# A change to a kernel

A Trainium2 kernel in raw Bass. Each change is traced through the code before it is run; then its result is given, and at the end why.

## The inputs

The reference program's inputs, by name, type and shape:

~~~text
x: float32 [32, 128, 128]
ctx_1024: float32 [32, 128, 128]
mask_BxS2_if1: int32 [32, 128]
mask_BxS2_ik1: int32 [32, 128]
L0_xattn_W0: float32 [128, 128]
L0_xattn_W1: float32 [128, 128]
L0_ffn_router_w: float32 [8, 128]
L0_ffn_w1: float32 [8, 512, 128]
L0_ffn_b1: float32 [8, 512]
L0_ffn_w2: float32 [8, 128, 512]
L0_ffn_b2: float32 [8, 128]
L1_xattn_Wq: float32 [128, 128]
L1_xattn_bq: float32 [128]
L1_xattn_Wk: float32 [128, 128]
L1_xattn_bk: float32 [128]
L1_xattn_Wv: float32 [128, 128]
L1_xattn_bv: float32 [128]
L1_xattn_Wp: float32 [128, 128]
L1_xattn_bp: float32 [128]
L1_ffn_router_w: float32 [8, 128]
L1_ffn_router_b: float32 [8]
L1_ffn_W: float32 [8, 128, 256]
L1_ffn_V: float32 [8, 128, 256]
L1_ffn_W_out: float32 [8, 256, 128]
L2_xattn_ln1_w: float32 [128]
L2_xattn_ln1_b: float32 [128]
L2_xattn_ln2_w: float32 [128]
L2_xattn_ln2_b: float32 [128]
L2_xattn_Wq: float32 [128, 1024]
L2_xattn_Wkv: float32 [128, 2048]
L2_xattn_Wo: float32 [1024, 128]
L2_ffn_gate_w: float32 [128, 8]
L2_ffn_gate_up_w: float32 [8, 128, 512]
L2_ffn_down_w: float32 [8, 256, 128]
L3_xattn_Wq_w: float32 [128, 128]
L3_xattn_Wq_b: float32 [128]
L3_xattn_Wk_w: float32 [128, 128]
L3_xattn_Wk_b: float32 [128]
L3_ffn_gate_w: float32 [128, 8]
L3_ffn_w1: float32 [8, 128, 512]
L3_ffn_b1: float32 [8, 512]
L3_ffn_w2: float32 [8, 512, 128]
L3_ffn_b2: float32 [8, 128]
~~~

## The kernel

This version passes the check below. Parts that the changes do not touch are left out, as marked.

~~~python
from contextlib import ExitStack
import itertools
import concourse.bass as bass
from concourse import mybir
import numpy as np
ALU = mybir.AluOpType
ACT = mybir.ActivationFunctionType
AX = mybir.AxisListType
F32 = mybir.dt.float32
BF16 = mybir.dt.bfloat16
I32 = mybir.dt.int32
U32 = mybir.dt.uint32
F32R = mybir.dt.float32r
F16 = mybir.dt.float16
P = 128
B = 32
G = 4
NG = B // G
E = 8
# ... lines 20 to 46 left out
    def __init__(self, counter, names, behind=0):
        self.base, self.names = counter.value + behind, names
        self.counter, self.seen = counter, 0
# ... lines 50 to 53 left out
    def at(self, turn, name):
        return turn * len(self.names) + (self.base + self.names.index(name) + 1)
    def close(self, turns):
        assert self.names == [] or (self.seen and self.seen % len(self.names) == 0), (self.seen, len(self.names))
        self.counter.value = self.base + turns * len(self.names)
# ... lines 59 to 61 left out
    def link(self, ins=None):
        self.eng.drain()
class Counter:
    def __init__(self, sem):
        self.sem, self.value = sem, 0
# ... lines 67 to 73 left out
        self.PE, self.ACT, self.DVE, self.POOL = (Steps(c, n, k) for c, n, k in zip(counters, (pe, act, dve, pool), behind))
# ... lines 75 to 77 left out
def build(nc, A, out):
    with ExitStack() as top:
# ... lines 80 to 87 left out
        def counter(name):
            return Counter(top.enter_context(nc.semaphore(name)))
        ps = top.enter_context(nc.psum_tensor("psum_banks", [P, 8, 512], F32))
        bank = [ps[:, i, :] for i in range(8)]
        X = sb("x_rows", [P, B, P])
# ... lines 93 to 106 left out
        ident = sb("ident", [P, P])
# ... lines 108 to 112 left out
        router = sb("router", [P, 4, E])
# ... lines 114 to 116 left out
        MX = sb("top_logits", [P, B, E])
        IX = sb("top_experts", [P, B, E])
        LG = sb("logits", [P, B, E])
# ... lines 120 to 160 left out
        act_done = counter("act_done")
        dve_done = counter("dve_done")
        pool_done = counter("pool_done")
# ... lines 164 to 195 left out
        latents_normed = counter("latents_normed")
        context_normed = counter("context_normed")
        latents_turned = counter("latents_turned")
        context_turned = counter("context_turned")
# ... lines 200 to 205 stand in the diff
        sums_turned = counter("sums_turned")
        sums_added = counter("sums_added")
        tail_stored = counter("tail_stored")
        tail_turned_made = counter("tail_turned_made")
        tail_kept = counter("tail_kept")
        logits_made = counter("logits_made")
        logits_read = counter("logits_read")
        y_turned = counter("y_turned")
        y_hi = counter("y_hi")
        y_kept = counter("y_kept")
        y_added = counter("y_added")
        pads_made = counter("pads_made")
        pads_stored = counter("pads_stored")
        hot_made = counter("hot_made")
        places_made = counter("places_made")
        places_read = counter("places_read")
# ... lines 222 to 241 left out
        def flat(ap):
            return ap.rearrange("p a d -> p (a d)")
# ... lines 244 to 253 left out
        with ExitStack() as ph:
            block = ph.enter_context(nc.Block())
            @block.sync
            def _(sp):
# ... lines 258 to 262 left out
                sp.dma_start(router[:, 0, :], A["L0_ffn_router_w"].rearrange("e h -> h e"), allow_slow_non_contiguous=True).then_inc(first_weights.sem, 16)
            @block.gpsimd
            def _(pool):
                for c in stream_counters:
                    pool.drain().then_inc(c[3].sem, 1)
                pool.memset(ident[:, :], 0.0).then_inc(pool_done.sem, 1)
                pool.wait_ge(pool_done.sem, 1)
# ... lines 270 to 277 left out
                pool.iota(row_number[:, :], [[P, B]], base=0, channel_multiplier=1, allow_small_or_imprecise_dtypes=True).then_inc(pool_done.sem, 1)
                pool.wait_ge(pool_done.sem, 2)
                pool.affine_select(out=tri[:, :], in_=tri[:, :], compare_op=ALU.is_gt, fill=0.0, base=0,
                                   pattern=[[1, P]], channel_multiplier=-1)
                for base, sign in ((0, 1), (7, -1)):
                    pool.affine_select(out=blocks[:, 0:P].rearrange("p (h c) -> p h c", c=8), in_=blocks[:, 0:P].rearrange("p (h c) -> p h c", c=8),
                                       compare_op=ALU.is_ge, fill=0.0, base=base, pattern=[[-8 * sign, 16], [0, 8]], channel_multiplier=sign)
                    pool.affine_select(out=blocks[:, P:P + 16], in_=blocks[:, P:P + 16], compare_op=ALU.is_ge, fill=0.0, base=base,
                                       pattern=[[-8 * sign, 16]], channel_multiplier=sign).then_inc(pool_done.sem, 1)
                    pool.wait_ge(pool_done.sem, 3 if sign == 1 else 4)
# ... lines 288 to 307 left out
        dve_done.value, pool_done.value = 1, 4
# ... lines 309 to 359 left out
        rows_loaded.value, weights_b.value = 16, 32
# ... lines 361 to 397 left out
        def norm_rows(dve, ch, i, tail, st, src, dst, signal, free=None):
# ... lines 399 to 435 left out
        def combine(dve, ch, g, layer):
            slots = CHOICES[layer]
            for k in range(slots):
                for j in range(G):
                    t = g * G + j
                    xt = flat(X[:, bass.ds(t, 1), :])
# ... lines 442 to 446 left out
        def tile_in(t):
            return lambda j: t[:, j, :]
# ... lines 449 to 455 left out
        def tail_norms(dve, ch, i, SS, st, T, taken=False):
# ... lines 457 to 464 left out
        def tail_dve(dve, ch, g, i, S, tl, logits_bank, hot=None):
            dve.wait_ge(S.pe.sem, S.PE.at(i, "logits"))
            lg, mx = (group(LG, g), group(MX, g)) if isinstance(g, int) else (tl["lg"], tl["mx"])
# ... lines 468 to 491 left out
            pe.wait_ge(S.act.sem, S.ACT.at(i, "tail_turned"))
# ... lines 493 to 522 left out
        def turn_group(pe, bank_, src):
            for j in range(G):
                ins = pe.transpose(bank_[:, j * P:(j + 1) * P], src(j), ident[:, :])
            return ins
        N = W * G
# ... lines 528 to 575 left out
        def count_group(pe, out_, chosen):
            def columns(hot, first, last):
                return hot[:, first:last, :].rearrange("p t e -> p (t e)")
            for k, hot in enumerate(chosen):
                pe.matmul(out_[:, 0:G * E], tri[:, :], columns(hot, 0, G), start=(k == 0), stop=True, skip_group_check=True)
                for d in range(1, G):
                    pe.matmul(out_[:, d * E:G * E], ones[:, :], columns(hot, 0, G - d), start=False, stop=True, skip_group_check=True)
                for j in range(G):
                    ins = pe.matmul(out_[:, G * E:(G + 1) * E], ones[:, :], columns(hot, j, j + 1), start=False, stop=True, skip_group_check=True)
            return ins
        def spread_first(pool, SS, i, w):
            pool.wait_ge(SS[w].act.sem, SS[w].ACT.at(i, "tail_kept"))
# ... lines 588 to 598 left out
        def attention_0():
            with ExitStack() as ph:
                SS = streams(pe=["turn_ctx", "keys"] + [f"{n}{h}" for h in range(2) for n in ("turn_u", "scores", "turn_p", "mixed")],
                             act=["ctx_turned", "keys_kept"] + [f"{n}{h}" for h in range(2) for n in ("u_turned", "exp", "p_turned")],
                             dve=["u_normed", "max0", "u_new", "max1"], pool=["x_and_u"])
                T = []
# ... lines 605 to 613 left out
                FIRST = streams(pe=["kv_in", "kv"], act=["ctx_kept", "k_exp"], dve=["k_less", "v_scaled", "kv_masked"], tail=False, behind=SS)
# ... lines 615 to 941 left out
        HEADS, HD = 16, 64
# ... lines 943 to 956 left out
        QUARTERS = 4
# ... lines 958 to 1164 left out
        def experts(layer):
# ... lines 1166 to 1178 left out
            with ExitStack() as ph:
# ... lines 1180 to 1309 left out
                def _(act):
# ... lines 1311 to 1329 left out
                    if fixed:
                        for whole, parts in HEAD_PARTS:
                            for n in range(QUARTERS):
                                own = slice(n * HEADS // QUARTERS, (n + 1) * HEADS // QUARTERS)
# ... lines 1334 to 1336 left out
                def _(dve):
# ... lines 1338 to 1344 left out
                    def step(k, u):
# ... lines 1346 to 1364 left out
                        if fixed and exists(k):
                            if k < QUARTERS * len(HEAD_PARTS):
                                whole, parts = HEAD_PARTS[k // QUARTERS]
                                n = k % QUARTERS
                                own = slice(n * HEADS // QUARTERS, (n + 1) * HEADS // QUARTERS)
# ... lines 1370 to 1472 left out
        def attention_1(layer_before):
            assert layer_before in SCATTERED
            with ExitStack() as ph:
                SS = streams(pe=["turn_u", "q", "turn_q", "out", "turn_o", "proj"],
                             act=["u_turned", "q_exp", "q_turned", "o_turned"],
                             dve=["u_normed", "q_less", "o"])
                T = []
# ... lines 1480 to 1570 left out
                def _(pe):
# ... lines 1572 to 1582 left out
                    def body(w, i, S, t):
# ... lines 1584 to 1602 left out
                        biased(A_, 3, tile_in(t["uT"]), wsmall[:, 5, :]).then_inc(S.pe.sem, S.PE.tick("proj"))
# ... lines 1604 to 1615 left out
        def attention_2(layer_before):
            assert layer_before in SCATTERED
            with ExitStack() as ph:
                ycopy = sb_in(ph, "y_turned_copy", [P, 4, P])
                yrows = sb_in(ph, "y_rows", [P, 4, 4 * P], F32R)
# ... lines 1621 to 1625 left out
                out_sums = carve(flat(Y1[:, :, :]), 20 * P + 2 * G * (P + 1), [P, 2 * P])
# ... lines 1627 to 1630 left out
                latents = sb_in(ph, "latents_normed", [P, G, P])
                context = sb_in(ph, "context_normed", [P, G, P])
                tails = [carve(flat(Y1[:, :, :]), 20 * P + k * G * (P + 1), [P, G, P + 1]) for k in range(2)]
                last_tails = [carve(flat(XN[:, :, :]), k * G * (P + 1), [P, G, P + 1]) for k in range(2)]
                tail_turned = sb_in(ph, "tail_turned2", [P, G, P])
# ... lines 1636 to 1639 left out
                lg, mx, ix = sb_in(ph, "lg2", [P, G, E]), sb_in(ph, "mx2", [P, G, E]), sb_in(ph, "ix2", [P, G, E], U32)
                lg_f = flat(LG[:, :, :])
                hot = lg_f[:, 0:2 * G * E].rearrange("p (k j e) -> p k j e", k=2, e=E)
                both = lg_f[:, 64:80].bitcast(BF16)
                ends = lg_f[:, 176:184]
                place = lg_f[:, 184:216].rearrange("p (j e) -> p j e", e=E)
# ... lines 1646 to 1650 left out
                UNITS = 4 * B
                PAIRS = B // 2
                CYCLE = 16
                FIRST, LAST = -3, UNITS + 1
                STEPS = LAST - FIRST + 1
                S_BANKS, T_BANK, Z_BANK, Q_BANK, Y_BANK = (0, 2), 4, 5, 6, 7
                PEs = Steps(pe_done, ["probs_turned_0", "scores", "queries", "probs_turned_1", "mixed", "out"])
                ACs = Steps(act_done, ["probs_hi_0", "mixed_hi", "queries_hi", "probs_hi_1", "exp"])
                D = Steps(dve_done, ["probs_lo_0", "inverse", "mixed_kept", "max", "queries_lo", "probs_lo_1"])
# ... lines 1660 to 1663 left out
                def _(sp):
# ... lines 1665 to 1678 left out
                    sp.wait_ge(rows_spread.sem, 16 * 2 * G * NG)
                    load_first_tiles(sp, 2)
                def at(S, m, name):
                    return S.at(m - FIRST, name)
                def there(n):
                    return not isinstance(n, int) or 0 <= n < UNITS
                def norm_there(i):
                    return not isinstance(i, int) or 0 <= i < NG - 1
                def tail_there(i):
                    return not isinstance(i, int) or 1 <= i < NG
                def spread_there(i):
# ... lines 1690 to 1695 stand in the diff
                    return last_spots if isinstance(n, int) and n == NG - 1 else spots
                def signal(eng, S, sem, name, ins):
                    (ins or eng.drain()).then_inc(sem.sem, S.tick(name))
                def all_steps(step):
                    def run(eng):
                        for m in range(FIRST, 2 * CYCLE):
                            step(eng, m // CYCLE, m % CYCLE)
                        with eng.Fori(2, NG - 1) as i:
# ... lines 1704 to 1714 left out
                def _(pool):
                    def copy(p, s, half):
                        def own(parts):
                            return parts.rearrange("p (r h q) -> p r h q", r=2, h=2)[:, :, half, :]
                        y = KVT[:, bass.ds(p * 2, 2), half * P:(half + 1) * P]
                        hi, lo = yparts[:, 2 * s, :], yparts[:, 2 * s + 1, :]
                        pool.tensor_copy(own(hi), y)
                        pool.tensor_copy(own(flat(ycopy[:, :, :])), y)
                        pool.drain()
                        pool.tensor_tensor(own(lo), y, own(hi.bitcast(F32)), ALU.subtract).then_inc(pool_done.sem, 1)
                    def norm_context(n):
# ... lines 1726 to 1731 left out
                        ins.then_inc(context_normed.sem, 1)
# ... lines 1733 to 1739 left out
                    def scale_rows(n, half, dst):
                        at_, own = bass.ds(n * G, G), slice(half * G, (half + 1) * G)
                        pool.tensor_copy(group_scale[:, 3 + half, :], scale_of[:, half, at_])
                        pool.drain()
                        pool.tensor_tensor(dst[:, :, :], X[:, at_, :], row_mv[:, own, 0:1].to_broadcast([P, G, P]), ALU.subtract)
                        pool.drain()
                        return pool.tensor_tensor(dst[:, :, :], dst[:, :, :], group_scale[:, 3 + half, :].unsqueeze(2).to_broadcast([P, G, P]), ALU.mult)
                    def norm_part(n, c):
                        if c in (1, 2):
                            if c == 1:
                                pool.wait_ge(pairs_staged.sem, n * 16 + 16)
                            elif not isinstance(n, int):
                                pool.wait_ge(positions_made.sem, n - 2)
                            ins = add_pairs(n, c - 1)
                            if c == 2:
                                ins.then_inc(pairs_combined.sem, 1)
                            else:
                                pool.drain()
                        if c == 5:
                            if not (isinstance(n, int) and n == 0):
                                pool.wait_ge(context_turned.sem, n)
                            norm_context(n)
                        if c == 9:
                            pool.wait_ge(scales_made.sem, n + 1)
                            if not (isinstance(n, int) and n == 0):
                                pool.wait_ge(latents_turned.sem, n)
                            scale_rows(n, 0, latents).then_inc(latents_normed.sem, 1)
                    def tail_part(n, c):
                        if c == 10:
                            pool.wait_ge(scales_made.sem, n + 3)
                            if not (isinstance(n, int) and n == 0):
                                pool.wait_ge(rows_spread.sem, n * (16 * 2 * G))
                            scale_rows(n, 1, tails[0][:, :, 0:P]).then_inc(tail_ready.sem, 1)
# ... lines 1773 to 1778 stand in the diff
                    SPREAD = {3: (0, 1), 4: (2,), 6: (3, 4), 7: (5, 6), 8: (7,)}
                    def step(eng, i, c):
                        p, s, u, m = place_of(i, c)
                        ins = None
                        if there(m + 1):
                            k = (u + 1) % 2
                            pool.wait_ge(dve_done.sem, at(D, m, "inverse"))
                            ins = pool.tensor_tensor(probs[:, k, :, :], probs[:, k, :, :], rinv[:, k, :].unsqueeze(2).to_broadcast([P, 4, 256]), ALU.mult)
                        signal(pool, SCALED, probs_scaled, "scaled", ins)
                        if norm_there(i):
                            norm_part(i + 1, c)
                        if tail_there(i):
                            tail_part(i - 1, c)
                        if spread_there(i) and not (isinstance(i, int) and i == NG) and c in SPREAD:
# ... lines 1793 to 1799 stand in the diff
                    norm_context(0)
                    pool.wait_ge(turned_kept.sem, 2)
                    copy(0, 0, 0)
                    copy(0, 0, 1)
                    all_steps(step)(pool)
                    spread(NG - 2, range(2 * G))
                    spread(NG - 1, range(2 * G))
                def pe_step(pe, i, c):
# ... lines 1808 to 1812 left out
                    def turn_probs(c):
                        if not there(m):
                            return None
                        for h in range(4):
                            ins = pe.transpose(bank[T_BANK][:, h * P:(h + 1) * P], probs[:, par, h, c * P:(c + 1) * P], ident[:, :])
                        return ins
                    if isinstance(m, int) and m == FIRST:
                        pe.wait_ge(dve_done.sem, D.base)
                    else:
                        pe.wait_ge(dve_done.sem, at(D, m - 1, "probs_lo_1"))
# ... lines 1823 to 1828 stand in the diff
                            for h in range(2):
                                for k, (q, y) in enumerate(PARTS):
# ... lines 1831 to 1848 stand in the diff
                            pe.wait_ge(pool_done.sem, p3 * 2 + (pool_done.value + 2))
                        for h in range(2):
                            for k, (w, y) in enumerate(PARTS):
                                latents_of = yparts[:, 2 * s3 + y, :].rearrange("p (r h q) -> p r h q", r=2, h=2)[:, :, 1, :]
                                ins = pe.matmul(bank[Q_BANK][:, h * 256:(h + 1) * 256].rearrange("p (r q) -> p r q", r=2), wqk_parts[w][:, 2 * u3 + h, :], latents_of,
                                                start=(k == 0), stop=(k == 2))
                    signal(pe, PEs, pe_done, "queries", ins)
                    if there(m):
                        pe.wait_ge(dve_done.sem, at(D, m, "probs_lo_0"))
                    signal(pe, PEs, pe_done, "probs_turned_1", turn_probs(1))
                    ins = None
                    if there(m - 1):
                        pe.wait_ge(dve_done.sem, at(D, m, "mixed_kept"))
                        for r in range(2):
                            for k in range(2):
                                for n, (y, x) in enumerate(PARTS):
                                    ins = pe.matmul(bank[Z_BANK][:, r * 256:(r + 1) * 256], yrows[:, 2 * s1 + y, (2 * r + k) * P:(2 * r + k + 1) * P],
# ... lines 1866 to 1868 left out
                    if there(m - 2):
                        pe.wait_ge(dve_done.sem, at(D, m, "mixed_kept"))
                        if u0 == 0 and not (isinstance(p0, int) and p0 == 0):
                            pe.wait_ge(y_added.sem, p0 + y_added.value)
                        for h in range(2):
                            for k, (w, x) in enumerate(PARTS):
                                rows_of_head = mixed[x][:, par, :].rearrange("p (r h q) -> p r h q", r=2, h=2)[:, :, h, :]
# ... lines 1876 to 1911 stand in the diff
                    act.activation(KVT[:, bass.ds(n * G, G), dst:dst + P], bank[bank_][:, :].rearrange("p (j d) -> p j d", d=P), ACT.Identity,
                                   scale=cols[:, at_:at_ + 1], bias=cols[:, at_ + 1:at_ + 2]).then_inc(turned_kept.sem, 1)
                def roots(act, own, which):
                    act.wait_ge(spread_known.sem, spread_known.value + which)
# ... lines 1916 to 1926 stand in the diff
                    def keep(n, made, bank_, dst, name):
                        ins = None
                        if there(n):
                            act.wait_ge(pe_done.sem, at(PEs, m, made))
# ... lines 1931 to 1950 stand in the diff
                    if there(m + 2):
                        act.wait_ge(dve_done.sem, at(D, m, "max"))
                        for h in range(4):
# ... lines 1954 to 1966 stand in the diff
                    ch.link(ins)
                def aggregate(dve, ch, halves):
# ... lines 1969 to 1980 left out
                def keep_scales(dve, ch, *groups):
                    for half, n in enumerate(groups):
                        if n is not None:
# ... lines 1984 to 1994 stand in the diff
                    if c == 13:
                        for j in range(G):
                            ins = dve.max_index(ix[:, j, :], mx[:, j, :], lg[:, j, :])
                        ch.link(ins)
                    if c == 14:
                        dve.tensor_copy(flat(group(MX, n)), flat(mx[:, :, :]))
                        for k in range(2):
                            dve.tensor_scalar(rows_of(n)[k].bitcast(U32)[:, :, P], row_number[:, bass.ds(n * G, G)], 2.0, float(k), ALU.mult, ALU.add)
# ... lines 2003 to 2012 stand in the diff
                    dve.tensor_copy(to[:, :, :], spot_f[:, :, :]).then_inc(positions_made.sem, 1)
                def mix(dve, ch):
# ... lines 2015 to 2019 left out
                def side_work(dve, ch, i, c):
                    if c == 3 and norm_there(i):
# ... lines 2022 to 2039 left out
                def dve_step(dve, ch, i, c):
                    p, s, u, m = place_of(i, c)
                    par = u % 2
                    def keep_rest(n, hi_made, bank_, hi, lo, name):
                        ins = None
                        if there(n):
                            dve.wait_ge(act_done.sem, at(ACs, m, hi_made))
# ... lines 2047 to 2052 left out
                    if there(m + 1):
                        k = (u + 1) % 2
                        dve.wait_ge(act_done.sem, at(ACs, m - 1, "exp"))
                        ins = dve.reciprocal(rinv[:, k, :], sums[:, k, :])
                    signal(dve, D, dve_done, "inverse", ins)
                    keep_rest(m - 2, "mixed_hi", Z_BANK, mixed[0][:, par, :], mixed[1][:, par, :], "mixed_kept")
                    ins = None
                    if there(m + 2):
# ... lines 2061 to 2073 stand in the diff
                    pe.wait_ge(context_normed.sem, 1)
                    turn_group(pe, bank[Q_BANK], tile_in(context)).then_inc(context_turned.sem, 1)
                    pe.wait_ge(latents_normed.sem, 1)
# ... lines 2077 to 2091 stand in the diff
                    keep_turned(act, 0, Q_BANK, context_turned, 0, 2)
                    roots(act, slice(0, 2 * G), 1)
# ... lines 2094 to 2100 stand in the diff
                @block.vector
                def _(dve):
                    ch = Chain(dve)
                    dve.tensor_scalar(region, iota8[:, :], float(REGION), None, ALU.mult)
                    ch.link(dve.memset(row_mv[:, :, :], 1.0))
                    ch.link(dve.tensor_copy(ends, region))
                    dve.wait_ge(pairs_staged.sem, 16)
                    for k in range(2):
                        for j in range(G):
                            xt = x_tile(0)(j)
                            ins = dve.scalar_tensor_tensor(xt, staged[:, j, k, :], WT[:, k, j:j + 1], xt, ALU.mult, ALU.add)
                        ch.link()
                    dve.sem_inc(pairs_combined.sem, 1)
# ... lines 2114 to 2118 left out
                    for j in range(G):
                        ins = dve.tensor_scalar(latents[:, j, :], x_tile(0)(j), row_mv[:, j, 0:1], row_rstd[:, j:j + 1], ALU.subtract, ALU.mult)
                    ins.then_inc(latents_normed.sem, 1)
# ... lines 2122 to 2128 stand in the diff
                    dve.tensor_scalar(row_work[:, 0, G:2 * G], row_mv[:, G:2 * G, 1], EPS, -0.5, ALU.add, ALU.mult).then_inc(spread_known.sem, 1)
                    dve.wait_ge(roots_made.sem, roots_made.value + 2)
                    refine(dve, ch, 1)
                    for k in range(2):
                        for j in range(G):
# ... lines 2134 to 2141 stand in the diff
                    tile_tables(dve, ch, TILES_TOP2, ends, region, marks, scratch)
                    ch.link()
                    dve.tensor_tensor(scratch[:, 0, 0:B], MX[:, :, 1], MX[:, :, 0], ALU.subtract).then_inc(leads_made.sem, 1)
                    mix(dve, ch)
                for c in (spread_known, roots_made):
                    c.value += 2
                tables_made.value += 1
# ... lines 2149 to 2156 stand in the diff
            with ExitStack() as ph:
                SS = streams(pe=["k", "turn_u", "q", "scores", "turn_p", "mixed"],
                             act=["k_kept", "u_turned", "q_kept", "exp", "p_turned"], dve=["u_normed", "max"])
                T = []
# ... lines 2161 to 2170 left out
                place = sb_in(ph, "place3", [P, N, E])
                ends, region = sb_in(ph, "ends3", [P, E]), sb_in(ph, "region3", [P, E])
# ... lines 2173 to 2189 left out
                def _(pool):
                    for i in range(TURNS):
                        for w in range(W):
                            pool.wait_ge(SS[w].act.sem, SS[w].ACT.at(i, "tail_kept"))
                            pool.wait_ge(positions_made.sem, NG + i * W + w + 1)
# ... lines 2195 to 2197 left out
                def _(pe):
                    def body(w, i, S, t):
# ... lines 2200 to 2204 left out
                        turn_group(pe, B_, tile_in(t["u"])).then_inc(S.pe.sem, S.PE.tick("turn_u"))
# ... lines 2206 to 2215 left out
                        pe.wait_ge(S.act.sem, S.ACT.at(i, "exp"))
                        turn_group(pe, B_, tile_in(t["probs"])).then_inc(S.pe.sem, S.PE.tick("turn_p"))
# ... lines 2218 to 2224 left out
                    def counted(i, w):
                        pe.wait_ge(SS[w].dve.sem, SS[w].DVE.at(i, "logits_kept"))
                        count_group(pe, T[w]["B"], [hot[:, w * G:(w + 1) * G, :]]).then_inc(places_made.sem, 1)
# ... lines 2228 to 2233 left out
                def _(act):
                    def body(w, i, S, t):
# ... lines 2236 to 2242 left out
                        act.copy(flat(t["uT"][:, :, :]), B_[:, :]).then_inc(S.act.sem, S.ACT.tick("u_turned"))
# ... lines 2244 to 2250 left out
                        ins.then_inc(S.act.sem, S.ACT.tick("exp"))
# ... lines 2252 to 2263 left out
                def _(dve):
                    ch = Chain(dve)
                    def body(w, i, S, t):
# ... lines 2267 to 2271 left out
                        dve.wait_ge(S.act.sem, S.ACT.at(i, "exp"))
# ... lines 2273 to 2275 left out
                        for j in range(G):
                            xt = x_tile(g)(j)
# ... lines 2278 to 2281 left out
                    def placed(i, w):
                        own, B_ = slice(w * G, (w + 1) * G), T[w]["B"]
# ... lines 2284 to 2339 left out
~~~

## The check

Each version is built for the chip and then run in the instruction-level simulator with its race detector on. The run must end, and the outputs must be finite and agree with the reference within bounds. A version can fail by a data race, a semaphore race, a deadlock, NaN or inf, wrong values, a read of memory that it has not written, or a refusal by the build. The simulator fills memory that was never written with NaN and refuses most reads of bytes that still belong to an earlier tile.

## Change 1, to the kernel above

~~~diff
--- before.py
+++ after.py
@@ -200,6 +200,7 @@
         turned_kept = counter("turned_kept")
         scales_made = counter("scales_made")
         tail_ready = counter("tail_ready")
+        tail_copied = counter("tail_copied")
         ctx_put_away = counter("ctx_put_away")
         ctx_back = counter("ctx_back")
         parts_hi = counter("head_parts_hi")
@@ -1690,6 +1691,12 @@
                     return not isinstance(i, int) or 2 <= i <= NG
                 def sums_there(i, c):
                     return not isinstance(i, int) or 0 <= i * 2 + (0 if c == 3 else 1) - 1 < PAIRS - 1
+                def next_pair_there(m, u):
+                    return there(m + 8 - u)
+                def side_bank(u):
+                    return S_BANKS[1 - u % 2]
+                def rows_bank(u):
+                    return S_BANKS[1 - u % 2] + 1
                 def rows_of(n):
                     return last_tails if isinstance(n, int) and n == NG - 1 else tails
                 def spots_of(n):
@@ -1773,6 +1780,8 @@
                     def spread(n, which):
                         if which[0] == 0 and isinstance(n, int):
                             pool.wait_ge(positions_made.sem, n + 1)
+                        if which[0] == 0 and not (isinstance(n, int) and n == NG - 1):
+                            pool.wait_ge(tail_copied.sem, n + 1)
                         for x in which:
                             k, j = x // G, x % G
                             pool.indirect_dma_start(xb, bass.IndirectOffsetOnAxis(ap=spots_of(n)[:, k, j:j + 1], axis=0), rows_of(n)[k][:, j, :], None).then_inc(rows_spread.sem, 16)
@@ -1793,7 +1802,7 @@
                             spread(i - 2, SPREAD[c])
                         if u in (0, 4) and there(m) and not (isinstance(p, int) and p + 1 >= PAIRS):
                             if u == 0:
-                                pool.wait_ge(y_turned.sem, p + (y_turned.value + 1))
+                                pool.wait_ge(y_turned.sem, p * 2 + (y_turned.value + 2))
                             if c >= 8:
                                 pool.wait_ge(turned_kept.sem, i * 2 + (3 if u == 0 else 4))
                             copy(p + 1, 1 - s, u // 4)
@@ -1823,6 +1832,20 @@
                     if there(m):
                         pe.wait_ge(probs_scaled.sem, at(SCALED, m - 1, "scaled"))
                     signal(pe, PEs, pe_done, "probs_turned_0", turn_probs(0))
+                    if c in (7, 11) and norm_there(i):
+                        pe.wait_ge(turned_kept.sem, i * 2 + (3 if c == 7 else 4))
+                    if c == 12 and tail_there(i):
+                        pe.wait_ge(tail_kept.sem, i)
+                    if c == 13 and tail_there(i):
+                        pe.wait_ge(logits_read.sem, i)
+                    if c == 0 and spread_there(i) and there(m + 2):
+                        pe.wait_ge(places_read.sem, i - 1)
+                    if c in (4, 15) and sums_there(i, c - 1):
+                        pe.wait_ge(sums_added.sem, i * 2 + (0 if c == 4 else 1))
+                    if u == 6 and there(m + 2):
+                        pe.wait_ge(y_kept.sem, p * 2 + (y_kept.value + 3))
+                    if u == 0 and there(m):
+                        pe.wait_ge(y_kept.sem, p * 2 + (y_kept.value + 2))
                     ins = None
                     if there(m + 2):
                         for r in range(2):
@@ -1831,18 +1854,30 @@
                                     ins = pe.matmul(bank[S_BANKS[par] + r][:, h * 256:(h + 1) * 256], queries[q][:, h, r, :], yparts[:, 2 * s2 + y, r * 256:(r + 1) * 256],
                                                     start=(k == 0), stop=(k == 2))
                     signal(pe, PEs, pe_done, "scores", ins)
-                    if u == 6 and there(m + 2):
-                        pe.wait_ge(y_kept.sem, p + (y_kept.value + 2))
-                    if c in (7, 11) and norm_there(i):
-                        pe.wait_ge(turned_kept.sem, i * 2 + (3 if c == 7 else 4))
+                    if (c in (6, 10) and norm_there(i)) or (c in (11, 12, 15) and tail_there(i)) or (u in (5, 7) and next_pair_there(m, u)) or (c in (3, 14) and sums_there(i, c)):
+                        if not (isinstance(m, int) and m == FIRST):
+                            pe.wait_ge(act_done.sem, at(ACs, m - 1, "exp"))
+                    if u in (5, 7) and next_pair_there(m, u):
+                        r = (u - 5) // 2
+                        for k in range(2):
+                            ins = pe.transpose(bank[rows_bank(u)][:, k * P:(k + 1) * P], ycopy[:, 2 * r + k, :], ident[:, :])
+                        ins.then_inc(y_turned.sem, 1)
+                    if c == 6 and norm_there(i):
+                        pe.wait_ge(context_normed.sem, i + 2)
+                        turn_group(pe, bank[side_bank(u)], tile_in(context)).then_inc(context_turned.sem, 1)
+                    if c == 10 and norm_there(i):
+                        pe.wait_ge(latents_normed.sem, i + 2)
+                        turn_group(pe, bank[side_bank(u)], tile_in(latents)).then_inc(latents_turned.sem, 1)
+                    if c == 11 and tail_there(i):
+                        pe.wait_ge(tail_ready.sem, i)
+                        turn_group(pe, bank[side_bank(u)], tile_in(tails[0][:, :, 0:P])).then_inc(tail_turned_made.sem, 1)
                     if c == 12 and tail_there(i):
-                        pe.wait_ge(tail_kept.sem, i)
-                    if c == 13 and tail_there(i):
-                        pe.wait_ge(logits_read.sem, i)
-                    if c == 0 and spread_there(i) and there(m + 3):
-                        pe.wait_ge(places_read.sem, i - 1)
-                    if c in (4, 15) and sums_there(i, c - 1):
-                        pe.wait_ge(sums_added.sem, i * 2 + (0 if c == 4 else 1))
+                        tail_logits(pe, side_bank(u))
+                    if c == 15 and tail_there(i):
+                        pe.wait_ge(hot_made.sem, i)
+                        count_rows(pe, side_bank(u))
+                    if c in (3, 14) and sums_there(i, c):
+                        turn_sums(pe, i * 2 + (0 if c == 3 else 1), side_bank(u))
                     ins = None
                     if there(m + 3):
                         if u3 == 0:
@@ -1876,36 +1911,16 @@
                                 ins = pe.matmul(bank[Y_BANK][:, 0:2 * P].rearrange("p (r q) -> p r q", r=2), wvo_parts[w][:, 2 * u0 + h, :], rows_of_head,
                                                 start=(u0 == 0 and h == 0 and k == 0), stop=(u0 == 7 and h == 1 and k == 2), skip_group_check=True)
                     signal(pe, PEs, pe_done, "out", ins)
-                    if (c in (6, 10) and norm_there(i)) or (c in (11, 12, 15) and tail_there(i)) or (u == 5 and there(m + 3)) or (c in (3, 14) and sums_there(i, c)):
-                        pe.wait_ge(dve_done.sem, at(D, m, "queries_lo"))
-                    if u == 5 and there(m + 3):
-                        turn_group(pe, bank[Q_BANK], tile_in(ycopy)).then_inc(y_turned.sem, 1)
-                    if c in (3, 14) and sums_there(i, c):
-                        turn_sums(pe, i * 2 + (0 if c == 3 else 1))
-                    if c == 6 and norm_there(i):
-                        pe.wait_ge(context_normed.sem, i + 2)
-                        turn_group(pe, bank[Q_BANK], tile_in(context)).then_inc(context_turned.sem, 1)
-                    if c == 10 and norm_there(i):
-                        pe.wait_ge(latents_normed.sem, i + 2)
-                        turn_group(pe, bank[Q_BANK], tile_in(latents)).then_inc(latents_turned.sem, 1)
-                    if c == 11 and tail_there(i):
-                        pe.wait_ge(tail_ready.sem, i)
-                        turn_group(pe, bank[Q_BANK], tile_in(tails[0][:, :, 0:P])).then_inc(tail_turned_made.sem, 1)
-                    if c == 12 and tail_there(i):
-                        tail_logits(pe)
-                    if c == 15 and tail_there(i):
-                        pe.wait_ge(hot_made.sem, i)
-                        count_rows(pe)
-                def turn_sums(pe, pairs):
+                def turn_sums(pe, pairs, bank_):
                     pe.wait_ge(y_added.sem, pairs + y_added.value)
                     for r in range(2):
-                        ins = pe.transpose(bank[Q_BANK][:, r * P:(r + 1) * P], out_sums[:, r * P:(r + 1) * P], ident[:, :])
+                        ins = pe.transpose(bank[bank_][:, r * P:(r + 1) * P], out_sums[:, r * P:(r + 1) * P], ident[:, :])
                     ins.then_inc(sums_turned.sem, 1)
-                def count_rows(pe):
-                    count_group(pe, bank[Q_BANK], [both.rearrange("p (t e) -> p t e", e=E)]).then_inc(places_made.sem, 1)
-                def tail_logits(pe):
+                def count_rows(pe, bank_):
+                    count_group(pe, bank[bank_], [both.rearrange("p (t e) -> p t e", e=E)]).then_inc(places_made.sem, 1)
+                def tail_logits(pe, bank_):
                     for j in range(G):
-                        ins = pe.matmul(bank[Q_BANK][:, j * E:(j + 1) * E], tail_turned[:, j, :], router[:, 2, :], start=True, stop=True)
+                        ins = pe.matmul(bank[bank_][:, j * E:(j + 1) * E], tail_turned[:, j, :], router[:, 2, :], start=True, stop=True)
                     ins.then_inc(logits_made.sem, 1)
                 def keep_turned(act, n, bank_, src, dst, at_):
                     act.wait_ge(src.sem, n + 1)
@@ -1916,11 +1931,9 @@
                     act.activation(row_work[:, 2, own], row_work[:, 0, own], ACT.Ln, scale=-2.0)
                     act.drain()
                     act.activation(row_rstd[:, own], row_work[:, 2, own], ACT.Exp, scale=-0.5).then_inc(roots_made.sem, 1)
-                def keep_tail(act, n):
+                def keep_tail(act, n, bank_):
                     act.wait_ge(tail_turned_made.sem, n + 1)
-                    if not (isinstance(n, int) and n == NG - 1):
-                        act.copy(tails[1][:, :, 0:P], tails[0][:, :, 0:P])
-                    act.copy(flat(tail_turned[:, :, :]), bank[Q_BANK][:, :]).then_inc(tail_kept.sem, 1)
+                    act.copy(flat(tail_turned[:, :, :]), bank[bank_][:, :]).then_inc(tail_kept.sem, 1)
                 def act_step(act, i, c):
                     p, s, u, m = place_of(i, c)
                     par = u % 2
@@ -1931,20 +1944,21 @@
                             ins = act.copy(dst, bank[bank_][:, :])
                         signal(act, ACs, act_done, name, ins)
                     keep(m, "probs_turned_0", T_BANK, probsT[0][:, par, 0, :], "probs_hi_0")
-                    if c == 7 and norm_there(i):
-                        keep_turned(act, i + 1, Q_BANK, context_turned, 0, 2)
-                    if c == 11 and norm_there(i):
-                        keep_turned(act, i + 1, Q_BANK, latents_turned, P, 4)
-                    if c == 12 and tail_there(i):
-                        keep_tail(act, i - 1)
                     ins = None
                     if there(m - 2):
                         act.wait_ge(pe_done.sem, at(PEs, m - 1, "mixed"))
                         ins = act.copy(mixed[0][:, par, :], bank[Z_BANK][:, :])
                     signal(act, ACs, act_done, "mixed_hi", ins)
-                    if u == 6 and there(m + 2):
-                        act.wait_ge(y_turned.sem, p + (y_turned.value + 2))
-                        act.copy(yrows[:, 2 * (1 - s), :], bank[Q_BANK][:, :]).then_inc(y_hi.sem, 1)
+                    if u in (5, 7) and next_pair_there(m, u):
+                        r = (u - 5) // 2
+                        act.wait_ge(y_turned.sem, p * 2 + (y_turned.value + 3 + r))
+                        act.copy(yrows[:, 2 * (1 - s), r * 256:(r + 1) * 256], bank[rows_bank(u)][:, 0:256]).then_inc(y_hi.sem, 1)
+                    if c == 6 and norm_there(i):
+                        keep_turned(act, i + 1, side_bank(u), context_turned, 0, 2)
+                    if c == 10 and norm_there(i):
+                        keep_turned(act, i + 1, side_bank(u), latents_turned, P, 4)
+                    if c == 11 and tail_there(i):
+                        keep_tail(act, i - 1, side_bank(u))
                     keep(m + 3, "queries", Q_BANK, queries[0][:, :, :, :].rearrange("p h r q -> p (h r q)"), "queries_hi")
                     keep(m, "probs_turned_1", T_BANK, probsT[0][:, par, 1, :], "probs_hi_1")
                     ins = None
@@ -1954,13 +1968,15 @@
                             ins = act.activation(probs[:, par, h, :], bank[S_BANKS[par] + h // 2][:, (h % 2) * 256:(h % 2 + 1) * 256], ACT.Exp,
                                                  bias=nmax[:, par, h:h + 1], accum_out=sums[:, par, h:h + 1])
                     signal(act, ACs, act_done, "exp", ins)
+                    if c == 12 and tail_there(i):
+                        act.copy(tails[1][:, :, 0:P], tails[0][:, :, 0:P]).then_inc(tail_copied.sem, 1)
                 def keep_sums(dve, p, m):
                     dve.wait_ge(pe_done.sem, at(PEs, m - 1, "out"))
                     dve.tensor_copy(out_sums[:, :], bank[Y_BANK][:, 0:2 * P]).then_inc(y_added.sem, 1)
-                def add_sums(dve, pairs):
+                def add_sums(dve, pairs, bank_):
                     dve.wait_ge(sums_turned.sem, pairs)
                     xt = flat(X[:, bass.ds((pairs - 1) * 2, 2), :])
-                    dve.tensor_tensor(xt, xt, bank[Q_BANK][:, 0:2 * P], ALU.add).then_inc(sums_added.sem, 1)
+                    dve.tensor_tensor(xt, xt, bank[bank_][:, 0:2 * P], ALU.add).then_inc(sums_added.sem, 1)
                 def row_stats(dve, ch, n, half):
                     for j in range(G):
                         ins = dve.bn_stats(row_stats_[:, half, j, :], x_tile(n)(j))
@@ -1984,11 +2000,16 @@
                             dve.tensor_copy(scale_of[:, half, bass.ds(n * G, G)], row_rstd[:, half * G:(half + 1) * G])
                     ch.link()
                     dve.sem_inc(scales_made.sem, 1)
+                def read_logits(dve, n, bank_):
+                    dve.wait_ge(logits_made.sem, n + 1)
+                    dve.tensor_copy(flat(lg[:, :, :]), bank[bank_][:, 0:G * E]).then_inc(logits_read.sem, 1)
+                def read_places(dve, ch, n, bank_):
+                    dve.wait_ge(places_made.sem, n + 1)
+                    ch.link(dve.tensor_tensor(place[:, :, :], bank[bank_][:, 0:G * E].rearrange("p (j e) -> p j e", e=E), ends.unsqueeze(1).to_broadcast([P, G, E]), ALU.add))
+                    dve.tensor_tensor(ends, ends, bank[bank_][:, G * E:(G + 1) * E], ALU.add).then_inc(places_read.sem, 1)
                 def tail_part(dve, ch, n, c):
                     if c == 12:
-                        dve.wait_ge(logits_made.sem, n + 1)
-                        ch.link(dve.tensor_copy(flat(lg[:, :, :]), bank[Q_BANK][:, 0:G * E]))
-                        dve.sem_inc(logits_read.sem, 1)
+                        ch.link()
                         for j in range(G):
                             ins = dve.max(mx[:, j, :], lg[:, j, :])
                         ch.link(ins)
@@ -2003,10 +2024,6 @@
                             ins = dve.tensor_tensor(hot[:, k, :, :], ix[:, :, k:k + 1].to_broadcast([P, G, E]), iota8[:, :].unsqueeze(1).to_broadcast([P, G, E]), ALU.is_equal)
                         ch.link(ins)
                         dve.tensor_tensor(both, lg_f[:, 0:G * E], lg_f[:, G * E:2 * G * E], ALU.add).then_inc(hot_made.sem, 1)
-                    if c == 15:
-                        dve.wait_ge(places_made.sem, n + 1)
-                        ch.link(dve.tensor_tensor(place[:, :, :], bank[Q_BANK][:, 0:G * E].rearrange("p (j e) -> p j e", e=E), ends.unsqueeze(1).to_broadcast([P, G, E]), ALU.add))
-                        dve.tensor_tensor(ends, ends, bank[Q_BANK][:, G * E:(G + 1) * E], ALU.add).then_inc(places_read.sem, 1)
                 def positions(dve, ch, to):
                     ch.link(dve.tensor_tensor(hot[:, :, :, :], hot[:, :, :, :], place[:, :, :].unsqueeze(1).to_broadcast([P, 2, G, E]), ALU.mult))
                     ch.link(dve.tensor_reduce(spot_f[:, :, :], hot[:, :, :, :], AX.X, ALU.add))
@@ -2061,13 +2078,19 @@
                         dve.wait_ge(pe_done.sem, at(PEs, m, "scores"))
                         ins = dve.tensor_reduce(nmax[:, par, :], ps[:, S_BANKS[par]:S_BANKS[par] + 2, :].rearrange("p r (h k) -> p (r h) k", k=256), AX.X, ALU.max, negate=True)
                     signal(dve, D, dve_done, "max", ins)
-                    if u == 6 and there(m + 2):
-                        dve.wait_ge(y_hi.sem, p + (y_hi.value + 2))
-                        dve.tensor_tensor(yrows[:, 2 * (1 - s) + 1, :], bank[Q_BANK][:, :], yrows[:, 2 * (1 - s), :].bitcast(F32), ALU.subtract).then_inc(y_kept.sem, 1)
+                    if c == 12 and tail_there(i):
+                        read_logits(dve, i - 1, side_bank(u))
+                    if c == 15 and tail_there(i):
+                        read_places(dve, ch, i - 1, side_bank(u))
+                    if c in (3, 14) and sums_there(i, c):
+                        add_sums(dve, i * 2 + (0 if c == 3 else 1), side_bank(u))
+                    if u in (5, 7) and next_pair_there(m, u):
+                        r = (u - 5) // 2
+                        dve.wait_ge(y_hi.sem, p * 2 + (y_hi.value + 3 + r))
+                        own = slice(r * 256, (r + 1) * 256)
+                        dve.tensor_tensor(yrows[:, 2 * (1 - s) + 1, own], bank[rows_bank(u)][:, 0:256], yrows[:, 2 * (1 - s), own].bitcast(F32), ALU.subtract).then_inc(y_kept.sem, 1)
                     keep_rest(m + 3, "queries_hi", Q_BANK, *(q[:, :, :, :].rearrange("p h r q -> p (h r q)") for q in queries), "queries_lo")
                     keep_rest(m, "probs_hi_1", T_BANK, probsT[0][:, par, 1, :], probsT[1][:, par, 1, :], "probs_lo_1")
-                    if c in (3, 14) and sums_there(i, c):
-                        add_sums(dve, i * 2 + (0 if c == 3 else 1))
                     side_work(dve, ch, i, c)
                 @block.tensor
                 def _(pe):
@@ -2077,15 +2100,15 @@
                     turn_group(pe, bank[Z_BANK], tile_in(latents)).then_inc(latents_turned.sem, 1)
                     pe.wait_ge(turned_kept.sem, 2)
                     all_steps(pe_step)(pe)
-                    turn_sums(pe, PAIRS)
+                    turn_sums(pe, PAIRS, Q_BANK)
                     pe.wait_ge(tail_ready.sem, NG)
                     pe.wait_ge(places_read.sem, NG - 1)
                     turn_group(pe, bank[Q_BANK], tile_in(last_tails[0][:, :, 0:P])).then_inc(tail_turned_made.sem, 1)
                     pe.wait_ge(tail_kept.sem, NG)
-                    tail_logits(pe)
+                    tail_logits(pe, Q_BANK)
                     pe.wait_ge(logits_read.sem, NG)
                     pe.wait_ge(hot_made.sem, NG)
-                    count_rows(pe)
+                    count_rows(pe, Q_BANK)
                 @block.scalar
                 def _(act):
                     act.preload_act_table_set("natural_log_exp_and_others")
@@ -2094,7 +2117,7 @@
                     keep_turned(act, 0, Z_BANK, latents_turned, P, 4)
                     all_steps(act_step)(act)
                     roots(act, slice(G, 2 * G), 2)
-                    keep_tail(act, NG - 1)
+                    keep_tail(act, NG - 1, Q_BANK)
                     place_pads(act, range(E // 2, E), 0)
                     act.wait_ge(leads_made.sem, 1)
                     act.activation(scratch[:, 0, 0:B], scratch[:, 0, 0:B], ACT.Exp).then_inc(leads_exp.sem, 1)
@@ -2122,7 +2145,7 @@
                     dve.sem_inc(scales_made.sem, 1)
                     all_steps(lambda eng, i, c: dve_step(eng, ch, i, c))(dve)
                     keep_sums(dve, PAIRS, LAST + 1)
-                    add_sums(dve, PAIRS)
+                    add_sums(dve, PAIRS, Q_BANK)
                     ch.link()
                     row_stats(dve, ch, NG - 1, 1)
                     aggregate(dve, ch, [1])
@@ -2134,8 +2157,10 @@
                             ins = dve.tensor_scalar(last_tails[k][:, j, 0:P], x_tile(NG - 1)(j), row_mv[:, G + j, 0:1], row_rstd[:, G + j:G + j + 1], ALU.subtract, ALU.mult)
                         if k == 0:
                             ins.then_inc(tail_ready.sem, 1)
-                    for c in range(12, 16):
+                    read_logits(dve, NG - 1, Q_BANK)
+                    for c in range(12, 15):
                         tail_part(dve, ch, NG - 1, c)
+                    read_places(dve, ch, NG - 1, Q_BANK)
                     ch.link()
                     dve.tensor_copy(pad_at, ends[0:1, :]).then_inc(ends_known.sem, 1)
                     positions(dve, ch, last_spots)
@@ -2149,8 +2174,9 @@
                 for c in (PEs, ACs, D, SCALED):
                     c.close(STEPS)
                 pool_done.value += 2 * PAIRS
-                for c in (y_turned, y_hi, y_kept, y_added):
-                    c.value += PAIRS
+                for c in (y_turned, y_hi, y_kept):
+                    c.value += 2 * PAIRS
+                y_added.value += PAIRS
                 weights_a.value += 16
         def attention_3(layer_before):
             SCALE = float(P) ** -0.5
~~~

### Trace

1. The hunks in order.
   - Counters: adds `tail_copied`.
   - Helpers: `next_pair_there`, `side_bank(u)` = `S_BANKS[1 - u % 2]`, and `rows_bank(u)` = that plus 1.
   - Pool `spread`: waits `tail_copied` at n + 1, except for n = NG - 1.
   - Pool copy: the `y_turned` wait becomes `p * 2 + (value + 2)`.
   - PE, before scores: seven reuse waits are gathered. The `y_kept` waits are now at u 6 and u 0, and `places_read` is gated by `there(m + 2)`.
   - PE, after scores: side transposes, logits, counts and sums go to the side banks. The `ycopy` turn is split over u 5 and u 7.
   - PE, end of step: the old Q_BANK side block and its `queries_lo` wait are removed.
   - `turn_sums`, `count_rows`, `tail_logits`, `keep_tail`, `add_sums`: take a bank argument.
   - ACT: `yrows` is written in halves of 256, `keep_turned` and `keep_tail` move earlier, and the copy into `tails[1]` comes after exp.
   - DVE: adds `read_logits` and `read_places`, the `add_sums` call moves up, and `y_kept` is signalled per half.
   - PE, ACT and DVE tails use Q_BANK. The final values of `y_turned`, `y_hi` and `y_kept` grow by 2 * PAIRS.

2. Bank reuse against scores. Step m writes the scores of unit m + 2 to `S_BANKS[par] + r`, which is banks 0,1 for even u and 2,3 for odd u. The side bank at m is the other pair, last filled at m - 1. The wait `at(ACs, m - 1, "exp")` stands before the side work, and exp itself waits for "max", so both readers are finished. At m = FIRST no scores came before. This direction closes.

3. Are the side results read before the next scores overwrite them?
   - c 6 puts context in bank 2, and c 7 waits `turned_kept` at 2i + 3. Two were kept in the prologue, so this is the matching count.
   - c 10 is matched at c 11 by 2i + 4.
   - c 11 is matched at c 12 by `tail_kept` i, and c 12 at c 13 by `logits_read` i.
   - c 15 in cycle i is matched at c 0 of cycle i + 1, where the printed value `i - 1` equals the old i.
   - Sums at c 3 and c 14 have pair counts 2i and 2i + 1, and the waits at c 4 and c 15 carry the same numbers.
   - For m = 128, `there(130)` is false, so no scores are written.

   Every side bank is covered.

4. The `y` counts. At m = -3, c = 13, u = 5, p = -1, and r = 0. ACT waits `y_turned` at base - 2 + 3 = base + 1, the first increment. At m = -1, u = 7, r = 1, the count is base + 2. At u 6, `y_kept` is -2 + 3 = 1, and at u 0 of p = 0 it is 2. A middle pair p = 5 gives 13 at u 5, after the 12 increments of pairs -1 to 4. The last turn is in p = 14, giving 32 = 2 * PAIRS, which agrees with the closing values. At u 7 with c 15, `rows_bank` is 1 and `side_bank` is 0, so two different banks.

5. Who writes `ycopy` before the new read? The read is
   `ins = pe.transpose(bank[rows_bank(u)][:, k * P:(k + 1) * P], ycopy[:, 2 * r + k, :], ident[:, :])`.
   The writer is Pool's `copy`: `pool.tensor_copy(own(flat(ycopy[:, :, :])), y)`. With "(r h q)" and `half`, half 0 writes slots 0 and 2 and half 1 writes slots 1 and 3. Completion is signalled once per half by the `pool_done` increment on the later subtract.
   In the old PE order, the step with u = 5 has u3 = 0, ran `pe.wait_ge(pool_done.sem, p3 * 2 + (pool_done.value + 2))` inside the queries block, and turned `ycopy` after that. The new transposes stand above the line `if u3 == 0:`, hence before that wait on the same queue.

6. Does some other edge replace it at the first trip? PE's prologue ends with `pe.wait_ge(turned_kept.sem, 2)` and enters m = -3. Pool passes `pool.wait_ge(turned_kept.sem, 2)` and only then runs `copy(0, 0, 0)` and `copy(0, 0, 1)`. At m = -3 PE waits `dve_done` at `D.base`. The `probs_scaled` wait needs `there(m)`, which is false. The reuse waits need `norm_there`, `tail_there` and the like, false for i = -1, and `sums_there(-1, c)` is false too. The u 6 and u 0 waits do not apply, scores are absent, and `m == FIRST` skips the exp wait. PE then reads slots 0 and 1 of `ycopy`. Both engines were released by the same two `turned_kept` increments, and nothing joins them again before the read.

7. A middle trip. Pool at u = 4 first signals "scaled", then runs `copy(p + 1, 1 - s, 1)`, which writes slots 1 and 3. PE at u = 5 waits "scaled" at m - 1, the signal of that same Pool step, issued before the copy. ACT's exp at m - 1 and DVE's `probs_lo_1` follow PE, ACT and DVE results and printed lines give neither a wait on this copy. Slot 1 is read at u = 5 while its write is unordered. The u = 7 half is safe, because the `pool_done` wait at u = 5 has passed by then. Lines 1808 to 1812, at the head of `pe_step`, are left out; no printed line shows a wait there. The Trainium skill, in its architecture overview, says the engines run in parallel and synchronize only through semaphores, so placement in the text orders nothing here.

8. Would `context_normed` or another Pool signal help? It is waited at c 6, after u = 5. The opposite direction, Pool overwriting `ycopy`, is held: at u = 0 it waits `y_turned` at 2p + 2, both halves of pair p.

9. `yrows` halves. ACT overwrites slot 1 - s at u 5 of pair p; the last mixed use of pair p - 1 is at u 0 (unit m - 1). Its first new use is at u 1, after the u 0 `y_kept` wait. This closes.

10. `tails[1]`. ACT copies at c 12, and spread n = i - 2 starts at c 3 after `tail_copied` n + 1. Pool rewrites `tails[0]` only after `rows_spread` of the earlier group, and that spread itself waited for the copy. NG - 1 uses `last_tails`. Ordered.

11. Deadlock. `tail_logits` at c 12 needs `tail_kept` from ACT c 11, which depends only on c 11 turns. `count_rows` needs `hot_made` from DVE c 14, earlier than its `read_places` at c 15. No cycle appears. All PSUM readers are ACT and DVE, and the Pool operands stay in SBUF.

12. Weighing. The bank plan and the counts hold. The moved `ycopy` turn lost its `pool_done` wait. The lack of order is present on every schedule, first at m = -3 and again at u = 5 of each later pair that has a successor. At m = -3 the read may also meet bytes not yet written, which could show as NaN, but the missing order is the cause and the pair of accesses conflicts whatever the timing. The forecast is a data race on `ycopy` between PE's transpose and Pool's copy.

Verdict before the run: it fails with a data race (chance of passing: 5 in 100).

### Result

The version failed with a data race.

~~~text
RaceCondition: Single-core race (core 0)
READ(y_turned_copy) without proper synchronization with prior op WRITE(y_turned_copy) which is Pool instruction #225, but this READ is only synchronized with Pool instructions through #223.
Prior Instruction I-6961 :  PL TensorCopy out=[dt.float32@y_turned_copy_set:[[512, 128], [256, 2], [1, 128]]] in=[dt.float32@expert_w_b_set:[[8224, 128], [256, 2], [1, 128]]] 
Current Instruction I-7589 :  PE Matmult out=[dt.float32@psum_banks_set+512:[[4096, 128], [1, 128]]] in=[dt.float32@ident_set:[[128, 128], [1, 128]], dt.float32@y_turned_copy_set:[[512, 128], [1, 128]]] start_tensor_calc=True stop_tensor_calc=True is_transpose=True tile_size=(128, 128) tile_position=(0, 0) 
~~~

## Trying a fix

Steps 5 and 6 found it: Pool #225 is half 0 of `copy(0, 0, 0)`; the READ, from slot 0 into bank 1, is m = -3's first transpose, synchronized only through #223. A repair can put the `pool_done` count before both `ycopy` halves.

~~~diff
--- before.py
+++ after.py
@@ -1860,4 +1860,6 @@
                     if u in (5, 7) and next_pair_there(m, u):
                         r = (u - 5) // 2
+                        if u == 5:
+                            pe.wait_ge(pool_done.sem, p3 * 2 + (pool_done.value + 2))
                         for k in range(2):
                             ins = pe.transpose(bank[rows_bank(u)][:, k * P:(k + 1) * P], ycopy[:, 2 * r + k, :], ident[:, :])
~~~

At u 5 the wait counts both copies of the next pair before slot 0 is read; u 7 inherits it in queue order. Its guard, `there(m + 3)`, equals that of the existing wait in the queries block. Pool's u 4 copy needs nothing from this PE step, so no cycle appears. The remaining risk is a second fault hidden behind the early stop, chiefly in the moved side work, whose left-out DVE `side_work` lines cannot be checked. Chance of passing: 77 in 100.

The patched version passed the check.

The run confirms the added order, and the two moved `ycopy` turns keep their new places; the patched version was not run on a chip. The patch cures the fault and gives up no part of the change. The older wait in the queries block, kept, now asks for the same count again.

## Why change 1 failed

Before the change, the `pool_done` wait in the queries block stood ahead of the `ycopy` turn on PE's queue and so covered it. The deciding rule is the Trainium skill's, in its architecture overview: engines run in parallel and synchronize only through semaphores. Sharing a release by `turned_kept` orders neither engine after the other. A chip could transpose stale or half-written rows (not run).

The trace in hindsight. The forecast was right. Steps 5 and 6 decided it, and both hold. Step 7's middle trip is sound for slot 1 but is not named by the message. Step 6 also rested on the left-out head of `pe_step`, which only step 7 names; the result settles that no wait there orders the pair. The bank and count findings of steps 2 to 4 are not contradicted, since the patched version keeps those lines and passes. Step 11 takes the call place of `hot_made` partly from left-out lines.

To carry over. When a read is moved earlier on its own queue, list the waits it used to stand behind, including those inside a neighbouring block for another operation, and check, at the first trip and at a middle one, that one of them or another chain of waits still covers the writer of each operand.
